# Score tiles of the causal diagonal packed several heads to a PSUM bank, a new stage schedule, and hardware loops unrolled in Python

A Trainium2 kernel in raw Bass, reviewed for correctness before it was run.

## The reference

~~~python
import numpy as np
import jax
import jax.numpy as jnp
def _softmax(x, axis=-1):
    return jax.nn.softmax(x, axis=axis)
def _gelu(x):
    return jax.nn.gelu(x, approximate=True)
def _silu(x):
    return jax.nn.silu(x)
def _sigmoid(x):
    return jax.nn.sigmoid(x)
def _layernorm(x, axis=-1, eps=1e-05):
    m = jnp.mean(x, axis=axis, keepdims=True)
    v = jnp.var(x, axis=axis, keepdims=True)
    return (x - m) / jnp.sqrt(v + eps)
def _scatter_add(tgt, idx, src, axis=0):
    return tgt.at[idx].add(src)
def _segment_sum(src, seg, n):
    return jax.ops.segment_sum(src, seg, n)
kernel_name = 'mk_seq_postln_d1_jaxref_r8_3904c6'
def setup_inputs(seed: int=0):
    np.random.seed(seed)
    _w = jnp.asarray
    def _L0_attn_setup():
        import jax, jax.numpy as jnp
        import numpy as np
        D_MODEL, N_HEADS, BATCH, SEQ = (128, 16, 2, 256)
        def get_freqs(seq, n_dim):
            inv_freq = 1.0 / 10000.0 ** (jnp.arange(0, n_dim, 2, dtype=jnp.float32) / n_dim)
            pos = jnp.arange(seq, dtype=jnp.float32)
            return pos[:, None] * inv_freq[None, :]
        def rope(x, freq):
            cos = jnp.cos(freq)[None, :, None, :]
            sin = jnp.sin(freq)[None, :, None, :]
            x1, x2 = (x[..., ::2], x[..., 1::2])
            r1 = x1 * cos - x2 * sin
            r2 = x1 * sin + x2 * cos
            return jnp.stack([r1, r2], axis=-1).reshape(x.shape)
        key = jax.random.key(seed)
        ks = jax.random.split(key, 5)
        w_scale = 0.01
        return {'x': jax.random.normal(ks[0], (BATCH, SEQ, D_MODEL), dtype=jnp.float32), 'qw': jax.random.normal(ks[1], (D_MODEL, D_MODEL), dtype=jnp.float32) * w_scale, 'kw': jax.random.normal(ks[2], (D_MODEL, D_MODEL), dtype=jnp.float32) * w_scale, 'vw': jax.random.normal(ks[3], (D_MODEL, D_MODEL), dtype=jnp.float32) * w_scale, 'ow': jax.random.normal(ks[4], (D_MODEL, D_MODEL), dtype=jnp.float32) * w_scale}
    _L0_attn_in = _L0_attn_setup()
    def _L0_ffn_setup():
        import jax, jax.numpy as jnp
        import numpy as np
        B, S, D, F, E, K = (4, 256, 128, 512, 4, 2)
        key = jax.random.key(seed)
        k = jax.random.split(key, 6)
        x = jax.random.normal(k[0], (B, S, D), jnp.float32)
        router_w = jax.random.normal(k[1], (D, E), jnp.float32) * D ** (-0.5)
        router_b = jnp.zeros((E,), jnp.float32)
        w1 = jax.random.normal(k[2], (E, D, F), jnp.float32) * 0.02
        w3 = jax.random.normal(k[3], (E, D, F), jnp.float32) * 0.02
        w2 = jax.random.normal(k[4], (E, F, D), jnp.float32) * 0.02
        return {'x': x, 'router_w': router_w, 'router_b': router_b, 'w1': w1, 'w3': w3, 'w2': w2}
    _L0_ffn_in = _L0_ffn_setup()
    _d = {'L0_attn_x': _L0_attn_in['x'], 'L0_attn_qw': _L0_attn_in['qw'], 'L0_attn_kw': _L0_attn_in['kw'], 'L0_attn_vw': _L0_attn_in['vw'], 'L0_attn_ow': _L0_attn_in['ow'], 'L0_ffn_router_w': _L0_ffn_in['router_w'], 'L0_ffn_router_b': _L0_ffn_in['router_b'], 'L0_ffn_w1': _L0_ffn_in['w1'], 'L0_ffn_w3': _L0_ffn_in['w3'], 'L0_ffn_w2': _L0_ffn_in['w2']}
    _x0 = _d['L0_attn_x']
    _d['L0_attn_x'] = jax.random.normal(jax.random.fold_in(jax.random.key(seed), 1), (2, 1024, 128), dtype=_x0.dtype)
    del _x0
    return _d
def reference(L0_attn_x, L0_attn_qw, L0_attn_kw, L0_attn_vw, L0_attn_ow, L0_ffn_router_w, L0_ffn_router_b, L0_ffn_w1, L0_ffn_w3, L0_ffn_w2):
    def _L0_attn_ref(x, qw, kw, vw, ow):
        import jax, jax.numpy as jnp
        import numpy as np
        D_MODEL, N_HEADS, BATCH, SEQ = (128, 16, 2, 256)
        def get_freqs(seq, n_dim):
            inv_freq = 1.0 / 10000.0 ** (jnp.arange(0, n_dim, 2, dtype=jnp.float32) / n_dim)
            pos = jnp.arange(seq, dtype=jnp.float32)
            return pos[:, None] * inv_freq[None, :]
        def rope(x, freq):
            cos = jnp.cos(freq)[None, :, None, :]
            sin = jnp.sin(freq)[None, :, None, :]
            x1, x2 = (x[..., ::2], x[..., 1::2])
            r1 = x1 * cos - x2 * sin
            r2 = x1 * sin + x2 * cos
            return jnp.stack([r1, r2], axis=-1).reshape(x.shape)
        batch, seq, dim = x.shape
        n_heads = N_HEADS
        n_dim = dim // n_heads
        Q = (x @ qw).astype(jnp.float32).reshape(batch, seq, n_heads, n_dim)
        K = (x @ kw).astype(jnp.float32).reshape(batch, seq, n_heads, n_dim)
        V = (x @ vw).astype(jnp.float32).reshape(batch, seq, n_heads, n_dim)
        freq = get_freqs(seq, n_dim)
        Q = rope(Q, freq)
        K = rope(K, freq)
        Q = jnp.transpose(Q, (0, 2, 1, 3))
        K = jnp.transpose(K, (0, 2, 1, 3))
        V = jnp.transpose(V, (0, 2, 1, 3))
        scale = jnp.sqrt(jnp.float32(n_dim))
        score = jnp.einsum('bhqd,bhkd->bhqk', Q, K) / scale
        causal = jnp.tril(jnp.ones((1, 1, seq, seq), dtype=jnp.float32))
        score = score - 10000000000.0 * (1.0 - causal)
        score = score - jnp.max(score, axis=-1, keepdims=True)
        weights = jax.nn.softmax(score, axis=-1)
        attn = jnp.einsum('bhqk,bhkd->bhqd', weights, V)
        merged = jnp.transpose(attn, (0, 2, 1, 3)).reshape(batch, seq, dim)
        return (merged @ ow).astype(x.dtype)
    def _L0_ffn_ref(x, router_w, router_b, w1, w3, w2):
        import jax, jax.numpy as jnp
        import numpy as np
        B, S, D, F, E, K = (4, 256, 128, 512, 4, 2)
        b, s, d = x.shape
        T = b * s
        e = router_w.shape[1]
        xf = x.reshape(T, d)
        logits = xf @ router_w + router_b
        probs = jax.nn.softmax(logits, axis=-1)
        top_p, top_i = jax.lax.top_k(probs, K)
        top_p = top_p / jnp.sum(top_p, axis=-1, keepdims=True)
        gates = jnp.zeros((T, e), xf.dtype).at[jnp.arange(T)[:, None], top_i].add(top_p)
        h = jax.nn.silu(jnp.einsum('td,edf->etf', xf, w1)) * jnp.einsum('td,edf->etf', xf, w3)
        expert_out = jnp.einsum('etf,efd->etd', h, w2)
        out = jnp.einsum('te,etd->td', gates, expert_out)
        return out.reshape(b, s, d)
    x = L0_attn_x
    x = _layernorm(x + _L0_attn_ref(x, L0_attn_qw, L0_attn_kw, L0_attn_vw, L0_attn_ow), axis=-1)
    x = _layernorm(x + _L0_ffn_ref(x, L0_ffn_router_w, L0_ffn_router_b, L0_ffn_w1, L0_ffn_w3, L0_ffn_w2), axis=-1)
    return x
_drawn_inputs = setup_inputs
def setup_inputs(seed=0):
    import zlib
    import numpy as np
    out = dict(_drawn_inputs(seed))
    spreads = {'L0_ffn_router_b': (0.0, 0.8)}
    factors = {'L0_attn_qw': 8.0,
     'L0_attn_kw': 8.0,
     'L0_attn_vw': 8.0,
     'L0_attn_ow': 8.0,
     'L0_ffn_router_w': 8.0,
     'L0_ffn_w1': 6.408,
     'L0_ffn_w3': 6.392,
     'L0_ffn_w2': 6.372}
    for name, (base, spread) in spreads.items():
        noise = np.random.default_rng([zlib.crc32(name.encode()), seed]).standard_normal(out[name].shape)
        drawn = base * np.exp(spread * noise) if base else spread * noise
        out[name] = jnp.asarray(drawn.astype(out[name].dtype))
    for name, factor in factors.items():
        out[name] = (out[name] * factor).astype(out[name].dtype)
    return out
~~~

## The kernel before

This version passed the check below.

Parts that the change does not touch are left out, as marked.

~~~python
from contextlib import ExitStack
import numpy as np
import concourse.bass as bass
from concourse import mybir
F32 = mybir.dt.float32
F32R = mybir.dt.float32r
BF16 = mybir.dt.bfloat16
ALU = mybir.AluOpType
ACT = mybir.ActivationFunctionType
AX = mybir.AxisListType
P = 128
B, S, D = 2, 1024, 128
H = 16
DH = D // H
E, F = 4, 512
T = B * S
EPS = 1e-5
GH = 4
QD = P // GH
NG = H // GH
GROUPS = B * NG
CH = 512
NC = S // CH
CHUNKS = T // CH
TI = CH // P
NB = CH // QD
KT = S // P
QROWS = 3 * DH + 2
KROWS = 3 * DH
MASKED = -1e30
FT = F // P
UNITS = E * FT
S_UNITS = [(0, j, 0) for j in range(CH // QD)]
S_UNITS += [(1, j, half) for j in range(CH // QD, S // QD) for half in range(2)]
T_UNITS = [(c, kt, h) for c in range(NC) for kt in range(TI * (c + 1)) for h in range(GH)]
NS = len(S_UNITS)
NT = len(T_UNITS)
SEG_S = [sum(u[0] == c for u in S_UNITS) for c in range(NC)]
SEG_T = [sum(u[0] == c for u in T_UNITS) for c in range(NC)]
NPV = NT // GH
SB = 3
TB = 3
HB = 4
PB = 3
C_STEPS = 15
C_FROM, C_EVERY = 4, 3
PROJ_FIRST = 6
PROJ_AT = (6, 14, 20)
V_AT = (10, 17, 19)
S_LATE, S_EARLY = 0, 3
MROWS_AT, NORM_AT, MROWS0_AT, NORM0_AT = 5, 12, 19, 25
def stage_plan(with_s, with_t):
    s_units = S_UNITS if with_s else []
    t_units = [(u, 0) for u in T_UNITS[GH:]] if with_t else []
    t_units += [(u, 1) for u in T_UNITS[:GH]] if with_s else []
    def s_work(units):
        return sum(60 + min(CH, QD * (j + 1) - half * CH) for _, j, half in units)
    def t_work(units):
        return sum(60 + CH - P * max(0, kt - TI * c) for (c, kt, _), _ in units)
    plan = []
    done_s = 0
    if not with_t:
        for unit in s_units:
            if done_s in PROJ_AT:
                plan.append(("P", PROJ_FIRST + PROJ_AT.index(done_s)))
            if done_s in V_AT:
                plan.append(("V", 1 + V_AT.index(done_s)))
            plan.append(("S", *unit))
            done_s += 1
            if done_s == SEG_S[0] + 5:
                plan.append(("MROWS", 0))
    for x, ((c, kt, h), ahead) in enumerate(t_units):
        at = T_UNITS.index((c, kt, h)) + NT * ahead
        plan.append(("T", c, kt, h, ahead))
        if not with_s and at >= C_FROM and (at - C_FROM) % C_EVERY == 0 and (at - C_FROM) // C_EVERY < C_STEPS:
            plan.append(("C", (at - C_FROM) // C_EVERY))
        part = min(1, t_work(t_units[S_LATE:x + 1]) / max(1, t_work(t_units[S_LATE:len(t_units) - S_EARLY])))
        while done_s < len(s_units) and s_work(s_units[:done_s + 1]) <= part * s_work(s_units):
            plan.append(("S", *s_units[done_s]))
            done_s += 1
        if h == GH - 1 and with_t and not with_s:
            t = at // GH - 2
            if t >= 0:
                plan.append(("PV", int(t >= TI), t - TI * (t >= TI)))
            if t == TI - 1:
                plan.append(("OCOPY", 0))
        elif h == GH - 1 and with_t:
            if kt >= 1:
                plan.append(("PV", c, kt - 1))
            else:
                before = NC - 1 if ahead else c - 1
                plan.append(("PV", before, TI * (before + 1) - 1))
                plan.append(("OCOPY", before))
        if with_t and at == MROWS_AT:
            plan.append(("MROWS", NC - 1))
        if with_t and at == NORM_AT:
            plan.append(("NORM", NC - 1))
        if with_s and with_t and at == MROWS0_AT:
            plan.append(("MROWS", 0))
        if with_t and at == NORM0_AT:
            plan.append(("NORM", 0))
    assert done_s == len(s_units)
    if not with_s:
        plan += [("PV", NC - 1, KT - 2), ("PV", NC - 1, KT - 1)]
        plan.append(("OCOPY", NC - 1))
        plan.append(("NORM", NC - 1))
    plan.append(("END",))
    uses = iter(range(len(plan)))
    return [(*step, next(uses)) if step[0] in ("MROWS", "NORM") else step for step in plan]
PROLOGUE = stage_plan(True, False)
STEADY = stage_plan(True, True)
LAST = stage_plan(False, True)
SMALL_0 = sum(x[0] in ("MROWS", "NORM") for x in PROLOGUE)
SMALL = sum(x[0] in ("MROWS", "NORM") for x in STEADY)
PIECE = 3 * E * F // (GROUPS - 2)
assert NS % SB == 0 and NT % TB == 0 and NPV % PB == 0
W2_LAG = 3
EO_STEP = FT - 1 + W2_LAG
TR_STEP = Y_STEP = EO_STEP + 1
STAT_STEP = Y_STEP + UNITS - FT + 1
VAR_STEP = RSTD_STEP = STAT_STEP + 1
Z_STEP = VAR_STEP + 1
HEAD = Z_STEP + 1 - UNITS
assert C_STEPS <= UNITS and Y_STEP + UNITS > Z_STEP
def transformer_block(nc, x_tok, x_feat, qw, kw, vw, ow, router_w, router_b, w_all,
                      cos_t, sin_t, ident_d, mask_d, tri_d, out):
    nc.disable_value_cache = True
    ctx = ExitStack()
    with ctx:
        def sb(name, shape, dt=F32):
            return ctx.enter_context(nc.sbuf_tensor(name, shape, dt))
        def sem(name):
            return ctx.enter_context(nc.semaphore(name))
        bank = [ctx.enter_context(nc.psum_tensor(f"bank{i}", [P, CH], F32)) for i in range(8)]
        s_bank, t_bank, o_bank, small_bank = bank[0:3], bank[3:6], bank[6], bank[7]
        q_dram = nc.dram_tensor("q_scratch", (B * H, QROWS, S), F32).ap()
        k_dram = nc.dram_tensor("k_scratch", (B * H, QD, S), F32).ap()
# ... lines 138 to 178 left out
        y_sb, z_sb = (num[:, 2, i, :].rearrange("p (i d) -> p i d", i=TI) for i in range(2))
        ld_proj, ld_v, ld_res, ld_small = (sem(n) for n in ("ld_proj", "ld_v", "ld_res", "ld_small"))
        ld_tab = [sem(f"ld_tab{c}") for c in range(NC)]
        ld_x = [sem(f"ld_x{ch}") for ch in range(CHUNKS)]
        ld_w = sem("ld_w")
        zeros_stored = sem("zeros_stored")
        ops_filled = sem("ops_filled")
        q_loaded = [[sem(f"q_loaded{u}{c}") for c in range(NC)] for u in range(2)]
        k_loaded = [[sem(f"k_loaded{u}{c}") for c in range(NC)] for u in range(2)]
        v_laid = [sem(f"v_laid{u}") for u in range(2)]
        rot_ready, proj_ready, turned, roped_ready, hi_ready, lo_ready = (sem(n) for n in (
            "rot_ready", "proj_ready", "turned", "roped_ready", "hi_ready", "lo_ready"))
        hilo_stored = [sem(f"hilo_stored{i}") for i in range(2)]
        v_proj, v_cleared, v_copied = (sem(n) for n in ("v_proj", "v_cleared", "v_copied"))
        s_ready, s_reduced = sem("s_ready"), sem("s_reduced")
        t_ready, t_exped = sem("t_ready"), sem("t_exped")
        masked, pv_done, o_copied = sem("masked"), sem("pv_done"), sem("o_copied")
        max_split, small_ready, small_read = sem("max_split"), sem("small_ready"), sem("small_read")
        rows_loaded = [sem(f"rows_loaded{c}") for c in range(NC)]
        dve_step, dve_turn, pool_turn = sem("dve_step"), sem("dve_turn"), sem("pool_turn")
        w_split, w_hi_done, small_cast = sem("w_split"), sem("w_hi_done"), sem("small_cast")
        c_mg, c_mgt, c_mgs, c_y, c_var, c_rstd, c_x1, c_x1t, c_hi, c_log, c_lo, c_tanh, c_store, c_top = (
            sem(n) for n in ("c_mg", "c_mgt", "c_mgs", "c_y", "c_var", "c_rstd", "c_x1", "c_x1t",
                             "c_hi", "c_log", "c_lo", "c_tanh", "c_store", "c_top"))
        c_done, c_x1s = sem("c_done"), sem("c_x1s")
        f_ab, f_silu, f_hid, f_hi, f_lo, f_eo, f_tr, f_y = (sem(n) for n in (
            "f_ab", "f_silu", "f_hid", "f_hi", "f_lo", "f_eo", "f_tr", "f_y"))
        f_w2 = sem("f_w2")
        c_step, f_step = sem("c_step"), sem("f_step")
        f_var, f_rstd, f_z = sem("f_var"), sem("f_rstd"), sem("f_z")
        out_stored = sem("out_stored")
        block = ctx.enter_context(nc.Block())
        @block.sync
        def _(sp):
            sp.sem_inc(out_stored, 16)
            for w, i in ((qw, 0), (kw, 2)):
                sp.dma_start(wqk[:, i, :], w).then_inc(ld_proj, 16)
            for ch in range(CHUNKS):
                sp.dma_start(xT[:, ch * CH:(ch + 1) * CH], x_feat[:, ch * CH:(ch + 1) * CH]).then_inc(ld_x[ch], 16)
                if ch < NC:
# ... lines 219 to 282 left out
            def stage(plan, s, u, small, load=False):
                n = s - 1
                v = 1 - u
                for step in plan:
                    if step[0] == "MROWS":
# ... lines 288 to 290 left out
                        for h in range(GH):
                            sp.dma_start(
                                q_op[to][h * QD + KROWS:h * QD + QROWS, c * NB:(c + 1) * NB, h, :].bitcast(F32),
                                max_rows[c][:, h * QD:(h + 1) * QD])\
                                .then_inc(rows_loaded[c], 16)
                    if not load:
                        continue
                    if step == ("T", 1, 0, 0, 0):
                        sp.wait_ge(t_ready, NT * n + SEG_T[0])
                        load_q(s + 1, v, 0)
                    if step == ("T", 1, TI, 0, 0):
                        sp.wait_ge(t_ready, NT * n + SEG_T[0] + TI * GH)
                        load_k(s + 1, v, 0)
                        sp.wait_ge(w_split, 1 + n)
                        sp.dma_start(w_raw[:, :], w_all[:, bass.ds(n * PIECE, PIECE)]).then_inc(ld_w, 16)
                    if step == ("END",):
                        sp.wait_ge(t_ready, NT * n + NT)
                        load_q(s + 1, v, 1)
                        load_k(s + 1, v, 1)
            stage(PROLOGUE, 0, 0, 0)
            with sp.Fori(0, GROUPS // 2 - 1) as i:
                stage(STEADY, i * 2 + 1, 1, i * (2 * SMALL) + SMALL_0, load=True)
                stage(STEADY, i * 2 + 2, 0, i * (2 * SMALL) + SMALL_0 + SMALL, load=True)
            stage(STEADY, GROUPS - 1, 1, SMALL_0 + (GROUPS - 2) * SMALL)
            stage(LAST, GROUPS, 0, SMALL_0 + (GROUPS - 1) * SMALL)
            with sp.Fori(0, CHUNKS) as ch:
                sp.wait_ge(f_z, 1 + ch + 1)
                sp.dma_start(out[bass.ds(ch * CH, CH), :].rearrange("(t p) d -> p t d", p=P), z_sb[:, :, :])\
                    .then_inc(out_stored, 16)
            sp.wait_ge(out_stored, 16 * CHUNKS + 16)
        @block.gpsimd
        def _(pool):
            for credit in (w_split,):
                pool.sem_inc(credit, 1)
            pool.memset(flat[0].bitcast(F32), 0.0).then_inc(ops_filled, 1)
            pool.memset(k_op[0][:, :].bitcast(F32), 1.0).then_inc(ops_filled, 1)
            for n in range(2 * CHUNKS):
                pool.wait_ge(turned, n + 1)
                if n >= 2:
                    pool.wait_ge(lo_ready, n - 1)
                pool.tensor_tensor(roped[:, n % 2, :], by_cos[:, n % 2, :], by_sin[:, n % 2, :], ALU.add)\
                    .then_inc(roped_ready, 1)
            pool.memset(flat[1].bitcast(F32), 0.0).then_inc(ops_filled, 1)
            pool.memset(o_sb[NC - 1][:, :], 1.0).then_inc(ops_filled, 1)
            pool.memset(minus_half[:, :], -0.5).then_inc(ops_filled, 1)
            def lay_v(g, b, u):
                pool.tensor_copy(v_op[u][:, :, :, 0:DH],
                                 v_tok[:, bass.ds(b * KT, KT), bass.ds(g * GH * DH, GH * DH)]
                                 .rearrange("p k (h d) -> p k h d", h=GH)).then_inc(v_laid[u], 1)
            def stage(plan, n, u, split=False):
                for step in plan:
                    if plan is STEADY and step == ("T", 1, 1, 0, 0):
                        pool.wait_ge(pv_done, PB + NPV * n)
                        lay_v((n + 1) % NG, (n + 1) // NG, u)
                    if step[0] == "C":
                        between(0, step[1], first=True)
                    if step[0] != "T":
                        continue
                    _, c, kt, h, ahead = step
                    if kt >= TI * c and h == GH - 1:
                        k = NT * ahead + T_UNITS.index((c, kt, h))
                        off = P * (kt - TI * c)
                        pool.wait_ge(t_exped, TB + NT * n + k + 1)
                        pool.sem_inc(pool_turn, 1)
                        tile = num[:, (k // GH) % PB, :, off:off + P]
                        pool.affine_select(out=tile, in_=tile, compare_op=ALU.is_ge, fill=0.0, base=0,
                                           pattern=[[0, GH], [1, P]], channel_multiplier=-1)\
                            .then_inc(masked, 1)
                    if split and step == ("T", 0, 0, GH - 1, 1):
                        pool.wait_ge(w_hi_done, n + 1)
                        pool.tensor_tensor(w_lo[:, bass.ds(n * PIECE, PIECE)], w_raw[:, :],
                                           w_hi[:, bass.ds(n * PIECE, PIECE)].bitcast(F32), ALU.subtract)\
                            .then_inc(w_split, 1)
            pool.wait_ge(v_cleared, 4)
            pool.wait_ge(v_copied, CHUNKS)
            lay_v(0, 0, 0)
            stage(PROLOGUE, -1, 0)
            with pool.Fori(0, GROUPS // 2 - 1) as i:
                stage(STEADY, i * 2, 1, split=True)
                stage(STEADY, i * 2 + 1, 0, split=True)
            stage(STEADY, GROUPS - 2, 1)
            def between(ch, r, first=False):
                if r == 3:
                    pool.wait_ge(c_var, ch + 1)
                    pool.tensor_tensor(rstd[:, :], veps[:, :], minus_half[:, :], ALU.pow).then_inc(c_rstd, 1)
            def experts(ch, n):
                if 1 <= n <= UNITS:
                    m = n - 1
                    pool.wait_ge(f_hi, ch * UNITS + m + 1)
                    pool.wait_ge(f_w2, ch * UNITS + m + 1)
                    pool.tensor_tensor(hid_lo[:, m % HB, :], hid[:, m % HB, :], hid_hi[:, m % HB, :].bitcast(F32),
                                       ALU.subtract).then_inc(f_lo, 1)
                if n == RSTD_STEP:
                    pool.wait_ge(f_var, ch + 1)
                    pool.tensor_tensor(rstd[:, :], veps[:, :], minus_half[:, :], ALU.pow).then_inc(f_rstd, 1)
            pool.wait_ge(ops_filled, 5)
            stage(LAST, GROUPS - 1, 0)
            for n in range(HEAD):
                experts(0, n)
            with pool.Fori(0, CHUNKS - 1) as i:
                for n in range(HEAD, HEAD + UNITS):
                    if n >= UNITS:
                        experts(i + 1, n - UNITS)
                    experts(i, n)
                    between(i + 1, n - HEAD)
            for n in range(HEAD, Z_STEP + 1):
                experts(CHUNKS - 1, n)
        @block.scalar
        def _(act):
            for credit in (c_hi, c_mgs, c_store, o_copied):
                act.sem_inc(credit, 1)
            act.wait_ge(ld_proj, 32)
            for i in (0, 2):
                pair = wqk[:, i, :].rearrange("p (n two) -> p n two", two=2)
                turn = wqk[:, i + 1, :].rearrange("p (n two) -> p n two", two=2)
                act.activation(turn[:, :, 0], pair[:, :, 1], ACT.Copy, scale=-1.0)
                act.activation(turn[:, :, 1], pair[:, :, 0], ACT.Copy).then_inc(rot_ready, 1)
            def copy_v(ch):
# ... lines 409 to 424 left out
            copy_v(3)
            act.sem_inc(t_exped, TB)
            def stage(plan, n, split=False):
                scale = float(DH) ** -0.5
                for step in plan:
                    if split and step == ("T", 0, 0, 0, 1):
                        act.wait_ge(ld_w, (n + 1) * 16)
                        act.activation(w_hi[:, bass.ds(n * PIECE, PIECE)], w_raw[:, :], ACT.Copy)\
                            .then_inc(w_hi_done, 1)
                    if step[0] == "T":
                        _, c, kt, h, ahead = step
                        k = NT * ahead + T_UNITS.index((c, kt, h))
                        off = P * max(0, kt - TI * c)
                        t = k // GH
                        act.wait_ge(t_ready, NT * n + k + 1)
                        if h == 0:
                            act.wait_ge(pv_done, NPV * n + t + 1)
                        act.activation(num[:, t % PB, h, off:CH], t_bank[k % TB][:, off:CH], ACT.Exp, scale=scale)\
                            .then_inc(t_exped, 1)
                    if step[0] == "OCOPY":
                        c = step[1]
                        act.wait_ge(pv_done, PB + NPV * n + (TI if c == 0 else NPV))
                        act.wait_ge(small_ready, SMALL_0 + SMALL * n + (2 if c == NC - 1 else 0))
                        act.activation(o_sb[c][:, :], o_bank[:, :], ACT.Copy).then_inc(o_copied, 1)
                    if step[0] == "C":
                        between(0, 0, 0, step[1], first=True)
            stage(PROLOGUE, -1)
            with act.Fori(0, GROUPS // 2 - 1) as i:
                stage(STEADY, i * 2, split=True)
                stage(STEADY, i * 2 + 1, split=True)
            stage(STEADY, GROUPS - 2)
            def between(ch, b, c, r, first=False):
                turns = bank[0] if first else bank[7]
                if r == 0:
                    act.wait_ge(small_read, SMALL_0 + (GROUPS - first) * SMALL)
                    act.wait_ge(c_mgt, 1 + ch)
                    act.activation(mg_w[:, :].rearrange("p (i g r) -> p i g r", i=TI, g=NG),
# ... lines 462 to 488 left out
            def experts_silu(ch, n):
                if n < UNITS:
                    act.wait_ge(f_ab, ch * UNITS + n + 1)
                    act.wait_ge(f_hid, ch * UNITS + n + 1)
                    act.activation(silu_sb[:, n % 2, :], bank[2 * (n % 2)][:, :], ACT.Silu).then_inc(f_silu, 1)
                if n >= EO_STEP and (n - EO_STEP) % FT == 0 and n < EO_STEP + UNITS:
                    e = (n - EO_STEP) // FT
                    act.wait_ge(f_w2, ch * UNITS + (FT * (e + 1) + HB))
                    act.wait_ge(f_tr, ch * E + e + 1)
                    act.activation(eo_sb[:, e % 2, :], bank[4 + e % 2][:, :], ACT.Copy).then_inc(f_eo, 1)
            stage(LAST, GROUPS - 1)
            act.sem_inc(f_eo, 2)
            for n in range(HEAD):
                experts_hi(0, n)
                experts_silu(0, n)
            with act.Fori(0, CHUNKS - 1) as i:
                for n in range(HEAD, HEAD + UNITS):
                    experts_hi(i, n)
                    if n >= UNITS:
                        experts_hi(i + 1, n - UNITS)
                    between(i + 1, (i + 1) // NC, (i + 1) % NC, n - HEAD)
                    experts_silu(i, n)
                    if n >= UNITS:
                        experts_silu(i + 1, n - UNITS)
            for n in range(HEAD, Z_STEP + 1):
                experts_hi(CHUNKS - 1, n)
                experts_silu(CHUNKS - 1, n)
        @block.vector
        def _(dve):
            for credit in (c_lo, c_done, c_x1, c_top, f_y, f_z):
                dve.sem_inc(credit, 1)
            steps = [0]
            def step_done(ins, looped=None):
                steps[0] += 1
                ins.then_inc(dve_step, 1)
                dve.wait_ge(dve_step, steps[0])
            dve.sem_inc(s_reduced, SB)
            dve.sem_inc(f_hid, 2)
# ... lines 527 to 555 left out
            def split_max(s, c, chain):
                m = CH // QD
                js = slice(c * m, (c + 1) * m)
                top_m = maxima[:, 0, js]
                dve.wait_ge(s_reduced, SB + NS * s + sum(SEG_S[:c + 1]))
                if c > 0:
                    dve.tensor_tensor(top_m, maxima[:, 0, js], maxima[:, 1, js], ALU.max).then_inc(dve_step, 1)
                    dve.wait_ge(dve_step, chain + 1)
                    chain = chain + 1
                dve.tensor_scalar(neg_max[c][:, 0:m].bitcast(F32R), top_m, -1.0, None, ALU.mult).then_inc(dve_step, 1)
                dve.wait_ge(dve_step, chain + 1)
                dve.scalar_tensor_tensor(neg_max[c][:, m:2 * m].bitcast(F32R), top_m, -1.0, neg_max[c][:, 0:m],
                                         ALU.mult, ALU.subtract).then_inc(max_split, 1)
            def stage(plan, s, chain, small):
                done = 0
                for step in plan:
                    if step[0] == "S":
# ... lines 573 to 575 left out
                        width = min(CH, QD * (j + 1) - lo)
                        dve.wait_ge(s_ready, NS * s + k + 1)
                        dve.tensor_reduce(maxima[:, half, j:j + 1], s_bank[k % SB][:, 0:width], AX.X, ALU.max)\
                            .then_inc(s_reduced, 1)
# ... lines 580 to 588 left out
                    if step[0] == "MROWS":
                        _, c, use = step
                        dve.wait_ge(small_ready, small + use + 1)
                        dve.tensor_copy(max_rows[c][:, :], small_bank[0:2 * CH // QD, 0:P]).then_inc(small_read, 1)
                    if step[0] == "NORM":
                        _, c, use = step
                        slot = s - 1 if c == NC - 1 and use < SMALL - 1 else s
                        view = small_bank[:, :].rearrange("p (i h r) -> p i h r", i=TI, h=GH)
                        dve.wait_ge(small_ready, small + use + 1)
                        dve.reciprocal(rden[:, :, :], view[:, :, :, DH]).then_inc(dve_step, 1)
                        dve.wait_ge(dve_step, chain + 1)
                        chain = chain + 1
                        dve.tensor_tensor(
# ... lines 602 to 604 left out
                            ALU.mult).then_inc(small_read, 1)
                    if step[0] == "C":
                        between(0, step[1], first=True)
            CHAIN_0, CHAIN = 3, 3 + NC
            base = steps[0]
            stage(PROLOGUE, 0, base, 0)
            with dve.Fori(0, GROUPS // 2 - 1) as i:
                for u in range(2):
                    stage(STEADY, i * 2 + (1 + u), i * (2 * CHAIN) + (base + CHAIN_0 + u * CHAIN),
                          i * (2 * SMALL) + (SMALL_0 + u * SMALL))
            stage(STEADY, GROUPS - 1, base + CHAIN_0 + (GROUPS - 2) * CHAIN, SMALL_0 + (GROUPS - 2) * SMALL)
            last_base = base + CHAIN_0 + (GROUPS - 1) * CHAIN
            def statistics(src, step_sem):
                for i in range(TI):
                    dve.bn_stats(stats[:, i, :], src(i)).then_inc(step_sem, 1)
            def variance(step_sem, chain, var_sem):
                for i in range(TI):
                    dve.wait_ge(step_sem, chain + (i + 1))
                    dve.sem_inc(dve_turn, 1)
                    dve.bn_aggr(mv[:, i, :], stats[:, i, :]).then_inc(step_sem, 1)
                dve.wait_ge(step_sem, chain + 2 * TI)
                dve.tensor_scalar(veps[:, :], mv[:, :, 1], EPS, None, ALU.add).then_inc(var_sem, 1)
            def normalise(src, dst, done_sem):
                for i in range(TI):
                    ins = dve.tensor_scalar(dst(i), src(i), mv[:, i, 0:1], rstd[:, i:i + 1], ALU.subtract, ALU.mult)
                ins.then_inc(done_sem, 1)
            def between(ch, r, first=False):
                C_CHAIN = 1 + 2 * TI + 12
                turns = bank[0] if first else bank[7]
                def then(ins, k):
                    ins.then_inc(c_step, 1)
# ... lines 636 to 687 left out
            def experts(ch, n):
# ... lines 689 to 693 left out
                if n >= Y_STEP and (n - Y_STEP) % FT == 0 and n < Y_STEP + UNITS:
# ... lines 695 to 700 left out
                    for i in range(TI):
                        before = y_sb[:, i, :] if e else \
                            x1[:, bass.ds(ch * TI + i, 1), :].rearrange("p i d -> p (i d)")
                        ins = dve.scalar_tensor_tensor(
                            y_sb[:, i, :], bank[6][:, i * D:(i + 1) * D],
                            gates[:, bass.ds(ch * TI + i, 1), e:e + 1].rearrange("p i e -> p (i e)"),
                            before, ALU.mult, ALU.add)
                    ins.then_inc(f_y, 1)
                if n == STAT_STEP:
# ... lines 710 to 716 left out
                    normalise(lambda i: y_sb[:, i, :], lambda i: z_sb[:, i, :], f_z)
            dve.wait_ge(ld_small, 16 * 6)
            dve.wait_ge(ld_res, 16)
            stage(LAST, GROUPS, last_base, SMALL_0 + (GROUPS - 1) * SMALL)
            for n in range(HEAD):
                experts(0, n)
            with dve.Fori(0, CHUNKS - 1) as i:
                for n in range(HEAD, HEAD + UNITS):
                    if n >= UNITS:
                        experts(i + 1, n - UNITS)
                    experts(i, n)
                    between(i + 1, n - HEAD)
            for n in range(HEAD, Z_STEP + 1):
                experts(CHUNKS - 1, n)
        @block.tensor
        def _(pe):
            for credit in (c_mgt, c_y, c_log, c_x1t):
                pe.sem_inc(credit, 1)
            pe.wait_ge(rot_ready, 2)
            def project(n):
                ch, is_k = divmod(n, 2)
                if n >= 2:
                    pe.wait_ge(turned, n - 1)
                if not is_k:
                    pe.wait_ge(ld_x[ch], 16)
                for turn in range(2):
# ... lines 743 to 761 left out
            def stage(plan, s, u, turn_u, turn_v, small):
# ... lines 763 to 769 left out
                for step in plan:
                    if step[0] == "S":
# ... lines 772 to 777 left out
                        diagonal = QD * (j + 1) - lo <= CH
                        pe.wait_ge(s_reduced, NS * s + k + 1)
                        ins = pe.matmul(s_bank[k % SB][:, 0:width], q_op[u][:, j, :, :].rearrange("p h q -> p (h q)"),
                                        k_op[u][:, lo:lo + width], start=True, stop=not diagonal)
                        if diagonal:
                            ins = pe.matmul(s_bank[k % SB][:, width - QD:width], ident_b[:, :], mask_b[:, :],
                                            start=False, stop=True)
                        ins.then_inc(s_ready, 1)
                    if step[0] == "P":
                        if step[1] + 1 < 2 * CHUNKS:
                            project(step[1] + 1)
                        else:
                            pe.wait_ge(turned, step[1])
                    if step[0] == "V":
                        project_v(step[1])
                    if plan is PROLOGUE and step == ("T", 0, 0, 0, 1):
                        pe.wait_ge(v_copied, CHUNKS)
                    if step[0] == "T":
                        _, c, kt, h, ahead = step
                        w = u if ahead else v
                        k = NT * ahead + T_UNITS.index((c, kt, h))
                        off = P * max(0, kt - TI * c)
                        once(rows_loaded[c], (n + ahead + 1) * (16 * GH), ("m", c, ahead))
                        pe.wait_ge(t_exped, NT * n + k + 1)
                        pe.matmul(t_bank[k % TB][:, off:CH].rearrange("p (j q) -> p j q", q=QD),
                                  k_op[w][:, kt * P:(kt + 1) * P],
                                  q_op[w][:, c * NB + off // QD:(c + 1) * NB, h, :], start=True, stop=True)\
                            .then_inc(t_ready, 1)
                    if step[0] == "PV":
                        _, c, kt = step
                        t = kt + (TI if c > 0 else 0)
                        off = P * max(0, kt - TI * c)
                        once(v_laid[v], turn_v, "v")
                        if kt == 0:
                            pe.wait_ge(o_copied, 1 + NC * n + c)
                        pe.wait_ge(t_exped, TB + NT * n + GH * (t + 1))
                        if kt >= TI * c:
                            pe.wait_ge(masked, NC * TI * n + kt + 1)
                        for h in range(GH):
                            ins = pe.matmul(o_bank[h * QD:(h + 1) * QD, off:CH], v_op[v][:, kt, h, :],
                                            num[:, t % PB, h, off:CH], start=kt == 0, stop=kt == TI * (c + 1) - 1,
                                            tile_position=(0, h * QD))
                        ins.then_inc(pv_done, 1)
                    if step[0] == "MROWS":
                        _, c, use = step
                        g = s if (c == 0 or plan is PROLOGUE) else n
                        pe.wait_ge(max_split, NC * g + c + 1)
                        pe.wait_ge(small_read, small + use)
                        pe.transpose(small_bank[0:2 * CH // QD, 0:P], neg_max[c][:, :], ident[:, :])\
                            .then_inc(small_ready, 1)
                    if step[0] == "NORM":
                        _, c, use = step
                        mine = c == 0 or use == SMALL - 1
                        pe.wait_ge(o_copied, 1 + NC * n + ((c + 1) if mine else 0))
                        pe.wait_ge(small_read, small + use)
                        for i in range(TI):
                            ins = pe.transpose(small_bank[:, i * P:(i + 1) * P], o_sb[c][:, i * P:(i + 1) * P],
                                               ident[:, :])
                        ins.then_inc(small_ready, 1)
                    if step[0] == "C":
                        between(0, step[1] - 1, first=True)
            stage(PROLOGUE, 0, 0, 1, 0, 0)
            pe.wait_ge(ops_filled, 5)
            with pe.Fori(0, GROUPS // 2 - 1) as i:
                stage(STEADY, i * 2 + 1, 1, i + 1, i + 1, i * (2 * SMALL) + SMALL_0)
                stage(STEADY, i * 2 + 2, 0, i + 2, i + 1, i * (2 * SMALL) + (SMALL_0 + SMALL))
            stage(STEADY, GROUPS - 1, 1, GROUPS // 2, GROUPS // 2, SMALL_0 + (GROUPS - 2) * SMALL)
            def between(ch, r, first=False):
                turns = bank[0] if first else bank[7]
                if r == 0:
                    pe.wait_ge(c_mg, ch + 1)
# ... lines 849 to 852 left out
                if r == 1:
                    pe.wait_ge(c_mgs, 1 + ch + 1)
                    for i in range(TI):
                        ins = pe.matmul(turns[:, i * D:(i + 1) * D], mg_t[:, i * P:(i + 1) * P], wo[:, :],
                                        start=True, stop=True)
                    ins.then_inc(c_y, 1)
                if r == 6:
# ... lines 860 to 869 left out
            def experts(ch, n):
# ... lines 871 to 880 left out
                if W2_LAG <= n < UNITS + W2_LAG:
# ... lines 882 to 890 left out
                    ins.then_inc(f_w2, 1)
                if n >= TR_STEP and (n - TR_STEP) % FT == 0 and n < TR_STEP + UNITS:
                    e = (n - TR_STEP) // FT
                    pe.wait_ge(f_eo, ch * E + e + 1 + 2)
# ... lines 895 to 898 left out
                    ins.then_inc(f_tr, 1)
            pe.wait_ge(s_reduced, SB + NS * GROUPS)
            pe.wait_ge(w_split, 1 + GROUPS - 2)
            pe.wait_ge(ld_small, 16 * 6)
            stage(LAST, GROUPS, 0, 0, GROUPS // 2, SMALL_0 + (GROUPS - 1) * SMALL)
            pe.wait_ge(c_top, 2)
            pe.sem_inc(f_w2, HB)
            pe.sem_inc(f_tr, 2)
            for n in range(HEAD):
                experts(0, n)
            pe.wait_ge(small_read, SMALL_0 + GROUPS * SMALL)
            with pe.Fori(0, CHUNKS - 1) as i:
                for n in range(HEAD, HEAD + UNITS):
                    if n >= UNITS:
                        experts(i + 1, n - UNITS)
                    experts(i, n)
                    between(i + 1, n - HEAD)
            for n in range(HEAD, Z_STEP + 1):
                experts(CHUNKS - 1, n)
def kernel(**inputs):
    import concourse.bacc as bacc
    from concourse.bass_utils import run_bass_kernel_spmd
    x = np.ascontiguousarray(inputs["L0_attn_x"])
# ... lines 922 to 941 left out
    args = [nc.dram_tensor(f"in_{n}", a.shape, mybir.dt.from_np(a.dtype), kind="ExternalInput").ap()
            for n, a in arrays.items()]
    out = nc.dram_tensor("out_tokens", (T, D), F32, kind="ExternalOutput").ap()
# ... lines 945 to 948 left out
~~~

## The change

The transposed-score units on the causal diagonal use only part of a PSUM bank. The change packs two or four heads into one matmul and one exp where the live width is 256 or 128 columns, which cuts the units per group from 48 to 38. The stage plan is rebuilt around a table of cumulative unit counts (`T_END`), with explicit lags for the PV products and new positions for the small transposes and the interleaved post-attention steps. All `Fori` loops become Python loops, so bank indices and wait values are constants, and two helper semaphores go away.

~~~diff
--- before.py
+++ after.py
@@ -31,33 +31,40 @@
 FT = F // P
 UNITS = E * FT
 S_UNITS = [(0, j, 0) for j in range(CH // QD)]
 S_UNITS += [(1, j, half) for j in range(CH // QD, S // QD) for half in range(2)]
-T_UNITS = [(c, kt, h) for c in range(NC) for kt in range(TI * (c + 1)) for h in range(GH)]
+def t_off(c, kt):
+    return P * max(0, kt - TI * c)
+def t_heads(c, kt):
+    return CH // (CH - t_off(c, kt))
+T_TILES = [(c, kt) for c in range(NC) for kt in range(TI * (c + 1))]
+T_UNITS = [(c, kt, h) for c, kt in T_TILES for h in range(0, GH, t_heads(c, kt))]
+T_END = [sum(u[:2] in T_TILES[:t + 1] for u in T_UNITS) for t in range(len(T_TILES))]
 NS = len(S_UNITS)
 NT = len(T_UNITS)
 SEG_S = [sum(u[0] == c for u in S_UNITS) for c in range(NC)]
 SEG_T = [sum(u[0] == c for u in T_UNITS) for c in range(NC)]
-NPV = NT // GH
+NPV = len(T_TILES)
 SB = 3
 TB = 3
 HB = 4
 PB = 3
 C_STEPS = 15
-C_FROM, C_EVERY = 4, 3
+C_AT = [4 + (5 * r) // 2 for r in range(15)]
 PROJ_FIRST = 6
 PROJ_AT = (6, 14, 20)
 V_AT = (10, 17, 19)
 S_LATE, S_EARLY = 0, 3
-MROWS_AT, NORM_AT, MROWS0_AT, NORM0_AT = 5, 12, 19, 25
+MROWS_AT, NORM_AT, MROWS0_AT, NORM0_AT = 5, 9, 18, 21
+PV_LAG, PV_LAG_LAST = 3, 6
 def stage_plan(with_s, with_t):
     s_units = S_UNITS if with_s else []
-    t_units = [(u, 0) for u in T_UNITS[GH:]] if with_t else []
-    t_units += [(u, 1) for u in T_UNITS[:GH]] if with_s else []
+    t_units = [(u, 0) for u in T_UNITS[T_END[0]:]] if with_t else []
+    t_units += [(u, 1) for u in T_UNITS[:T_END[0]]] if with_s else []
     def s_work(units):
         return sum(60 + min(CH, QD * (j + 1) - half * CH) for _, j, half in units)
     def t_work(units):
-        return sum(60 + CH - P * max(0, kt - TI * c) for (c, kt, _), _ in units)
+        return sum(60 + t_heads(c, kt) * (CH - t_off(c, kt)) for (c, kt, _), _ in units)
     plan = []
     done_s = 0
     if not with_t:
         for unit in s_units:
@@ -68,30 +75,23 @@
             plan.append(("S", *unit))
             done_s += 1
             if done_s == SEG_S[0] + 5:
                 plan.append(("MROWS", 0))
+    lag = PV_LAG if with_s else PV_LAG_LAST
+    def pv(t):
+        c, kt = T_TILES[t]
+        return [("PV", c, kt)] + ([("OCOPY", c)] if kt == TI * (c + 1) - 1 else [])
     for x, ((c, kt, h), ahead) in enumerate(t_units):
         at = T_UNITS.index((c, kt, h)) + NT * ahead
         plan.append(("T", c, kt, h, ahead))
-        if not with_s and at >= C_FROM and (at - C_FROM) % C_EVERY == 0 and (at - C_FROM) // C_EVERY < C_STEPS:
-            plan.append(("C", (at - C_FROM) // C_EVERY))
+        if not with_s and at in C_AT:
+            plan.append(("C", C_AT.index(at)))
         part = min(1, t_work(t_units[S_LATE:x + 1]) / max(1, t_work(t_units[S_LATE:len(t_units) - S_EARLY])))
         while done_s < len(s_units) and s_work(s_units[:done_s + 1]) <= part * s_work(s_units):
             plan.append(("S", *s_units[done_s]))
             done_s += 1
-        if h == GH - 1 and with_t and not with_s:
-            t = at // GH - 2
-            if t >= 0:
-                plan.append(("PV", int(t >= TI), t - TI * (t >= TI)))
-            if t == TI - 1:
-                plan.append(("OCOPY", 0))
-        elif h == GH - 1 and with_t:
-            if kt >= 1:
-                plan.append(("PV", c, kt - 1))
-            else:
-                before = NC - 1 if ahead else c - 1
-                plan.append(("PV", before, TI * (before + 1) - 1))
-                plan.append(("OCOPY", before))
+        if with_t and at - lag + 1 in T_END:
+            plan += pv(T_END.index(at - lag + 1))
         if with_t and at == MROWS_AT:
             plan.append(("MROWS", NC - 1))
         if with_t and at == NORM_AT:
             plan.append(("NORM", NC - 1))
@@ -100,10 +100,11 @@
         if with_t and at == NORM0_AT:
             plan.append(("NORM", 0))
     assert done_s == len(s_units)
     if not with_s:
-        plan += [("PV", NC - 1, KT - 2), ("PV", NC - 1, KT - 1)]
-        plan.append(("OCOPY", NC - 1))
+        for t in range(NPV):
+            if T_END[t] + lag > NT:
+                plan += pv(t)
         plan.append(("NORM", NC - 1))
     plan.append(("END",))
     uses = iter(range(len(plan)))
     return [(*step, next(uses)) if step[0] in ("MROWS", "NORM") else step for step in plan]
@@ -112,9 +113,9 @@
 LAST = stage_plan(False, True)
 SMALL_0 = sum(x[0] in ("MROWS", "NORM") for x in PROLOGUE)
 SMALL = sum(x[0] in ("MROWS", "NORM") for x in STEADY)
 PIECE = 3 * E * F // (GROUPS - 2)
-assert NS % SB == 0 and NT % TB == 0 and NPV % PB == 0
+assert NS % SB == 0 and NPV % PB == 0
 W2_LAG = 3
 EO_STEP = FT - 1 + W2_LAG
 TR_STEP = Y_STEP = EO_STEP + 1
 STAT_STEP = Y_STEP + UNITS - FT + 1
@@ -194,9 +195,9 @@
         t_ready, t_exped = sem("t_ready"), sem("t_exped")
         masked, pv_done, o_copied = sem("masked"), sem("pv_done"), sem("o_copied")
         max_split, small_ready, small_read = sem("max_split"), sem("small_ready"), sem("small_read")
         rows_loaded = [sem(f"rows_loaded{c}") for c in range(NC)]
-        dve_step, dve_turn, pool_turn = sem("dve_step"), sem("dve_turn"), sem("pool_turn")
+        dve_step = sem("dve_step")
         w_split, w_hi_done, small_cast = sem("w_split"), sem("w_hi_done"), sem("small_cast")
         c_mg, c_mgt, c_mgs, c_y, c_var, c_rstd, c_x1, c_x1t, c_hi, c_log, c_lo, c_tanh, c_store, c_top = (
             sem(n) for n in ("c_mg", "c_mgt", "c_mgs", "c_y", "c_var", "c_rstd", "c_x1", "c_x1t",
                              "c_hi", "c_log", "c_lo", "c_tanh", "c_store", "c_top"))
@@ -307,14 +308,14 @@
                         sp.wait_ge(t_ready, NT * n + NT)
                         load_q(s + 1, v, 1)
                         load_k(s + 1, v, 1)
             stage(PROLOGUE, 0, 0, 0)
-            with sp.Fori(0, GROUPS // 2 - 1) as i:
+            for i in range(0, GROUPS // 2 - 1):
                 stage(STEADY, i * 2 + 1, 1, i * (2 * SMALL) + SMALL_0, load=True)
                 stage(STEADY, i * 2 + 2, 0, i * (2 * SMALL) + SMALL_0 + SMALL, load=True)
             stage(STEADY, GROUPS - 1, 1, SMALL_0 + (GROUPS - 2) * SMALL)
             stage(LAST, GROUPS, 0, SMALL_0 + (GROUPS - 1) * SMALL)
-            with sp.Fori(0, CHUNKS) as ch:
+            for ch in range(0, CHUNKS):
                 sp.wait_ge(f_z, 1 + ch + 1)
                 sp.dma_start(out[bass.ds(ch * CH, CH), :].rearrange("(t p) d -> p t d", p=P), z_sb[:, :, :])\
                     .then_inc(out_stored, 16)
             sp.wait_ge(out_stored, 16 * CHUNKS + 16)
@@ -346,14 +347,13 @@
                         between(0, step[1], first=True)
                     if step[0] != "T":
                         continue
                     _, c, kt, h, ahead = step
-                    if kt >= TI * c and h == GH - 1:
-                        k = NT * ahead + T_UNITS.index((c, kt, h))
-                        off = P * (kt - TI * c)
-                        pool.wait_ge(t_exped, TB + NT * n + k + 1)
-                        pool.sem_inc(pool_turn, 1)
-                        tile = num[:, (k // GH) % PB, :, off:off + P]
+                    if kt >= TI * c and h + t_heads(c, kt) == GH:
+                        t = T_TILES.index((c, kt))
+                        off = t_off(c, kt)
+                        pool.wait_ge(t_exped, TB + NT * (n + ahead) + T_END[t])
+                        tile = num[:, t % PB, :, off:off + P]
                         pool.affine_select(out=tile, in_=tile, compare_op=ALU.is_ge, fill=0.0, base=0,
                                            pattern=[[0, GH], [1, P]], channel_multiplier=-1)\
                             .then_inc(masked, 1)
                     if split and step == ("T", 0, 0, GH - 1, 1):
@@ -364,9 +364,9 @@
             pool.wait_ge(v_cleared, 4)
             pool.wait_ge(v_copied, CHUNKS)
             lay_v(0, 0, 0)
             stage(PROLOGUE, -1, 0)
-            with pool.Fori(0, GROUPS // 2 - 1) as i:
+            for i in range(0, GROUPS // 2 - 1):
                 stage(STEADY, i * 2, 1, split=True)
                 stage(STEADY, i * 2 + 1, 0, split=True)
             stage(STEADY, GROUPS - 2, 1)
             def between(ch, r, first=False):
@@ -386,9 +386,9 @@
             pool.wait_ge(ops_filled, 5)
             stage(LAST, GROUPS - 1, 0)
             for n in range(HEAD):
                 experts(0, n)
-            with pool.Fori(0, CHUNKS - 1) as i:
+            for i in range(0, CHUNKS - 1):
                 for n in range(HEAD, HEAD + UNITS):
                     if n >= UNITS:
                         experts(i + 1, n - UNITS)
                     experts(i, n)
@@ -432,25 +432,26 @@
                         act.activation(w_hi[:, bass.ds(n * PIECE, PIECE)], w_raw[:, :], ACT.Copy)\
                             .then_inc(w_hi_done, 1)
                     if step[0] == "T":
                         _, c, kt, h, ahead = step
-                        k = NT * ahead + T_UNITS.index((c, kt, h))
-                        off = P * max(0, kt - TI * c)
-                        t = k // GH
-                        act.wait_ge(t_ready, NT * n + k + 1)
+                        k = NT * (n + ahead) + T_UNITS.index((c, kt, h))
+                        t = NPV * ahead + T_TILES.index((c, kt))
+                        off, heads = t_off(c, kt), t_heads(c, kt)
+                        act.wait_ge(t_ready, k + 1)
                         if h == 0:
                             act.wait_ge(pv_done, NPV * n + t + 1)
-                        act.activation(num[:, t % PB, h, off:CH], t_bank[k % TB][:, off:CH], ACT.Exp, scale=scale)\
-                            .then_inc(t_exped, 1)
+                        act.activation(num[:, t % PB, h:h + heads, off:CH],
+                                       t_bank[k % TB][:, 0:heads * (CH - off)].rearrange("p (h t) -> p h t", h=heads),
+                                       ACT.Exp, scale=scale).then_inc(t_exped, 1)
                     if step[0] == "OCOPY":
                         c = step[1]
                         act.wait_ge(pv_done, PB + NPV * n + (TI if c == 0 else NPV))
                         act.wait_ge(small_ready, SMALL_0 + SMALL * n + (2 if c == NC - 1 else 0))
                         act.activation(o_sb[c][:, :], o_bank[:, :], ACT.Copy).then_inc(o_copied, 1)
                     if step[0] == "C":
                         between(0, 0, 0, step[1], first=True)
             stage(PROLOGUE, -1)
-            with act.Fori(0, GROUPS // 2 - 1) as i:
+            for i in range(0, GROUPS // 2 - 1):
                 stage(STEADY, i * 2, split=True)
                 stage(STEADY, i * 2 + 1, split=True)
             stage(STEADY, GROUPS - 2)
             def between(ch, b, c, r, first=False):
@@ -500,9 +501,9 @@
             act.sem_inc(f_eo, 2)
             for n in range(HEAD):
                 experts_hi(0, n)
                 experts_silu(0, n)
-            with act.Fori(0, CHUNKS - 1) as i:
+            for i in range(0, CHUNKS - 1):
                 for n in range(HEAD, HEAD + UNITS):
                     experts_hi(i, n)
                     if n >= UNITS:
                         experts_hi(i + 1, n - UNITS)
@@ -607,9 +608,9 @@
                         between(0, step[1], first=True)
             CHAIN_0, CHAIN = 3, 3 + NC
             base = steps[0]
             stage(PROLOGUE, 0, base, 0)
-            with dve.Fori(0, GROUPS // 2 - 1) as i:
+            for i in range(0, GROUPS // 2 - 1):
                 for u in range(2):
                     stage(STEADY, i * 2 + (1 + u), i * (2 * CHAIN) + (base + CHAIN_0 + u * CHAIN),
                           i * (2 * SMALL) + (SMALL_0 + u * SMALL))
             stage(STEADY, GROUPS - 1, base + CHAIN_0 + (GROUPS - 2) * CHAIN, SMALL_0 + (GROUPS - 2) * SMALL)
@@ -619,9 +620,8 @@
                     dve.bn_stats(stats[:, i, :], src(i)).then_inc(step_sem, 1)
             def variance(step_sem, chain, var_sem):
                 for i in range(TI):
                     dve.wait_ge(step_sem, chain + (i + 1))
-                    dve.sem_inc(dve_turn, 1)
                     dve.bn_aggr(mv[:, i, :], stats[:, i, :]).then_inc(step_sem, 1)
                 dve.wait_ge(step_sem, chain + 2 * TI)
                 dve.tensor_scalar(veps[:, :], mv[:, :, 1], EPS, None, ALU.add).then_inc(var_sem, 1)
             def normalise(src, dst, done_sem):
@@ -719,9 +719,9 @@
             dve.wait_ge(ld_res, 16)
             stage(LAST, GROUPS, last_base, SMALL_0 + (GROUPS - 1) * SMALL)
             for n in range(HEAD):
                 experts(0, n)
-            with dve.Fori(0, CHUNKS - 1) as i:
+            for i in range(0, CHUNKS - 1):
                 for n in range(HEAD, HEAD + UNITS):
                     if n >= UNITS:
                         experts(i + 1, n - UNITS)
                     experts(i, n)
@@ -794,24 +794,25 @@
                         pe.wait_ge(v_copied, CHUNKS)
                     if step[0] == "T":
                         _, c, kt, h, ahead = step
                         w = u if ahead else v
-                        k = NT * ahead + T_UNITS.index((c, kt, h))
-                        off = P * max(0, kt - TI * c)
+                        k = NT * (n + ahead) + T_UNITS.index((c, kt, h))
+                        off, heads = t_off(c, kt), t_heads(c, kt)
                         once(rows_loaded[c], (n + ahead + 1) * (16 * GH), ("m", c, ahead))
-                        pe.wait_ge(t_exped, NT * n + k + 1)
-                        pe.matmul(t_bank[k % TB][:, off:CH].rearrange("p (j q) -> p j q", q=QD),
+                        pe.wait_ge(t_exped, k + 1)
+                        pe.matmul(t_bank[k % TB][:, 0:heads * (CH - off)].rearrange("p (h j q) -> p h j q", h=heads, q=QD),
                                   k_op[w][:, kt * P:(kt + 1) * P],
-                                  q_op[w][:, c * NB + off // QD:(c + 1) * NB, h, :], start=True, stop=True)\
+                                  q_op[w][:, c * NB + off // QD:(c + 1) * NB, h:h + heads, :]
+                                  .rearrange("p j h q -> p h j q"), start=True, stop=True)\
                             .then_inc(t_ready, 1)
                     if step[0] == "PV":
                         _, c, kt = step
                         t = kt + (TI if c > 0 else 0)
-                        off = P * max(0, kt - TI * c)
+                        off = t_off(c, kt)
                         once(v_laid[v], turn_v, "v")
                         if kt == 0:
                             pe.wait_ge(o_copied, 1 + NC * n + c)
-                        pe.wait_ge(t_exped, TB + NT * n + GH * (t + 1))
+                        pe.wait_ge(t_exped, TB + NT * n + T_END[t])
                         if kt >= TI * c:
                             pe.wait_ge(masked, NC * TI * n + kt + 1)
                         for h in range(GH):
                             ins = pe.matmul(o_bank[h * QD:(h + 1) * QD, off:CH], v_op[v][:, kt, h, :],
@@ -837,9 +838,9 @@
                     if step[0] == "C":
                         between(0, step[1] - 1, first=True)
             stage(PROLOGUE, 0, 0, 1, 0, 0)
             pe.wait_ge(ops_filled, 5)
-            with pe.Fori(0, GROUPS // 2 - 1) as i:
+            for i in range(0, GROUPS // 2 - 1):
                 stage(STEADY, i * 2 + 1, 1, i + 1, i + 1, i * (2 * SMALL) + SMALL_0)
                 stage(STEADY, i * 2 + 2, 0, i + 2, i + 1, i * (2 * SMALL) + (SMALL_0 + SMALL))
             stage(STEADY, GROUPS - 1, 1, GROUPS // 2, GROUPS // 2, SMALL_0 + (GROUPS - 2) * SMALL)
             def between(ch, r, first=False):
@@ -906,9 +907,9 @@
             pe.sem_inc(f_tr, 2)
             for n in range(HEAD):
                 experts(0, n)
             pe.wait_ge(small_read, SMALL_0 + GROUPS * SMALL)
-            with pe.Fori(0, CHUNKS - 1) as i:
+            for i in range(0, CHUNKS - 1):
                 for n in range(HEAD, HEAD + UNITS):
                     if n >= UNITS:
                         experts(i + 1, n - UNITS)
                     experts(i, n)
~~~

## The check

The check is the build for the chip, then a run in the instruction-level simulator with its race detector on. The run must end, and the outputs must be finite and agree with the reference within bounds. The ways it can end:

A. it passes
B. a data race: two accesses to the same memory (SBUF, PSUM or DRAM) that nothing orders, a PSUM bank conflict among them
C. a semaphore race: a wait that different increments can meet, or an increment or clear that is not ordered with a wait and can change what the wait sees
D. deadlock or hang: instructions wait on each other for ever, whether the build finds the cycle, the simulator stops, or the run times out
E. NaN or inf turns up in an output or on the way
F. wrong values: finite, but they differ from the reference by more than the check allows
G. a read of memory that was never written or still holds another tile's data, or an access out of bounds
H. the build refuses the kernel: no space, an operand or instruction that the hardware rules do not allow, or a check of the builder such as low-precision accumulation
I. the chip stops the program with an error

## The review, before the run

**Unit counts.** `t_heads` gives 1, 1, 2, 4 for offsets 0, 128, 256, 384. The c=0 tiles hold 4+4+2+1 = 11 units and the c=1 tiles hold 20+4+2+1 = 27, so NT = 38. `T_END` is 4, 8, 10, 11, 15, 19, 23, 27, 31, 35, 37, 38, and NPV = 12.

**t_bank.** 38 is not a multiple of TB = 3, but `k = NT * (n + ahead) + T_UNITS.index(...)` is now global on both PE and ACT. PE waits `t_exped >= k + 1` with a credit of 3, so exp k-3 has released the bank. ACT waits `t_ready >= k + 1`. Safe.

**Layout.** PE writes columns in order (h, j, q), and ACT reads them as `"p (h t) -> p h t"` into `num[:, t % PB, h:h + heads, off:CH]`. Widths are 512, 384, 2×256 and 4×128, so each fits one bank. The moving operand has three free dimensions, which looks legal.

**num slots.** Every tile begins at h = 0, where ACT waits `pv_done >= NPV * n + t + 1`. Since 12 % 3 = 0, PE, ACT and Pool agree on `t % PB`.

**Masks.** Pool waits `TB + NT * (n + ahead) + T_END[t]`. It makes eight masks per group, which matches PE's `NC * TI * n + kt + 1`.

**PV order.** In STEADY, PV 0 to 11 fall after units 6, 10, 12, 13, 17, 21, 25, 29, 33, 37, 39 and 40, so all are inside the stage. In LAST the lag of 6 requires adjacent tile pairs to hold at least 3 units. The tightest pair is 2+1 = 3: PV 1 follows unit 13, and unit 14 needs exp 11. This just works. The tail loop adds tiles 9, 10 and 11.

**Small bank.** The order of uses is still MROWS 1, NORM 1, MROWS 0, NORM 0. At unit 18, 24 S units are already issued. The prologue's MROWS 0 sits after 21, so the wait on `max_split` can be met. OCOPY 0 comes after unit 13, or 16 in LAST, before NORM 0 at 21.

**SP loads.** `SEG_T[0]` = 11, and `SEG_T[0] + TI * GH` = 27 covers T(1, 0..3). Safe.

**Unrolling.** Register values become Python ints, and `bass.ds` accepts them. The removed `dve_turn` and `pool_turn` have no visible waiter.

**Interleaved C steps: least trusted.** The old rule placed step r at 4 + 3r, the last at 46, inside the old 48 units. The new list is `C_AT = [4 + (5 * r) // 2 for r in range(15)]`: 4, 6, 9, 11, 14, 16, 19, 21, 24, 26, 29, 31, 34, 36, 39. LAST has no ahead units, so `at` runs only from 4 to 37. The test `if not with_s and at in C_AT` never meets 39, and `("C", 14)` is never emitted. Nothing asserts that all `C_STEPS` = 15 steps are in the plan, and no tail adds the missing one.

For chunk 0, ACT, DVE and Pool therefore never run `between(0, ..., 14)`, and PE never runs r = 13. The bodies for late r are hidden. By data flow, the last steps should be the DVE gate computation that follows the logits and tanh. The later chunks still run every r through `n - HEAD`.

If r = 14 holds work, chunk 0 lacks increments. PE's `pe.wait_ge(c_top, 2)`, a DVE wait for finished gates, or the next chunk's `c_step` chain (`C_CHAIN` = 21 per chunk) would then wait for a count that never arrives. DVE is in order, so the other engines stall behind it. If the gates were read without such a wait, NaN would appear instead. The change survives only if r = 14 is empty, which `C_STEPS = 15` makes less likely.

**Numerics.** The same products and exps are computed, so no new rounding arises.

Chances: A 0.30, B 0.04, C 0.02, D 0.52, E 0.04, F 0.02, G 0.03, H 0.02, I 0.01.

Forecast: D

## The result

The version read memory that it had not written, or went out of bounds.

~~~text
RuntimeError: Attempt to read data for sbuf tensor gates (id: 63) accessed memory that's uninitialized
~~~

## The repair

A later version passed the same check. Against the failing version:

~~~diff
--- before.py
+++ after.py
@@ -43,19 +43,19 @@
 NT = len(T_UNITS)
 SEG_S = [sum(u[0] == c for u in S_UNITS) for c in range(NC)]
 SEG_T = [sum(u[0] == c for u in T_UNITS) for c in range(NC)]
 NPV = len(T_TILES)
 SB = 3
 TB = 3
 HB = 4
 PB = 3
 C_STEPS = 15
-C_AT = [4 + (5 * r) // 2 for r in range(15)]
+C_AT = [4 + (7 * r) // 3 for r in range(C_STEPS)]
 PROJ_FIRST = 6
 PROJ_AT = (6, 14, 20)
 V_AT = (10, 17, 19)
 S_LATE, S_EARLY = 0, 3
 MROWS_AT, NORM_AT, MROWS0_AT, NORM0_AT = 5, 9, 18, 21
 PV_LAG, PV_LAG_LAST = 3, 6
 def stage_plan(with_s, with_t):
     s_units = S_UNITS if with_s else []
     t_units = [(u, 0) for u in T_UNITS[T_END[0]:]] if with_t else []
~~~

## Why

**The fault.** The post-attention work of chunk 0 is cut into `C_STEPS = 15` steps that `stage_plan` mixes into the LAST plan. After the change a step is emitted only by

`if not with_s and at in C_AT:`

with `C_AT = [4 + (5 * r) // 2 for r in range(15)]`. The values are 4, 6, 9, 11, 14, 16, 19, 21, 24, 26, 29, 31, 34, 36 and 39.

**The range of `at`.** The same change packs heads on the diagonal. The c=0 tiles hold 4 + 4 + 2 + 1 = 11 units and the c=1 tiles 16 + 11 = 27, so NT falls from 48 to 38. LAST is built with `with_s` false. Its list is `T_UNITS[T_END[0]:]` with no ahead units, so `at` runs from 4 to 37. Position 39 is never met and `("C", 14)` is left out of the plan without a complaint. The old rule put that step at 4 + 3 × 14 = 46, inside a range that ended at 47.

**What is lost.** For chunk 0, the scalar, vector and Pool engines skip `between(0, ...)` for r = 14. The tensor engine calls `between(0, step[1] - 1, first=True)`, so it skips r = 13. Pool's printed `between` acts only at r = 3 and loses nothing. The later chunks run `between(i + 1, n - HEAD)` over 16 values of r and lose nothing.

**How the message arises.** The vector engine's `experts` uses `gates[:, bass.ds(ch * TI + i, 1), e:e + 1]` as a per-partition scalar. For `ch` = 0 the middle index of `gates` runs from 0 to 3. With FT = 4, UNITS = 16 and W2_LAG = 3, EO_STEP is 6, Y_STEP is 7, Z_STEP is 22 and HEAD is 23 − 16 = 7. The first such read is therefore at n = 7 in the first trip (i = 0) of the chunk loop.

In that trip `experts(i, n)` stands before `between(i + 1, n - HEAD)`. The vector engine meets the unwritten gates before it enters chunk 1's steps. The tool reports `gates` as read while uninitialised.

**The repair.** One line changes: `C_AT = [4 + (7 * r) // 3 for r in range(C_STEPS)]`. It gives 4, 6, 8, 11, 13, 15, 18, 20, 22, 25, 27, 29, 32, 34 and 36. All are distinct and none exceeds 37, so all 15 steps are emitted and the missing work runs. This is a cure: nothing is memset and no check is weakened. Writing `range(C_STEPS)` for `range(15)` changes no value. The earlier positions of most other steps come with the new slope; leaving the first 14 and moving only the last from 39 to 37 would also emit every step, not run. Nothing yet asserts that every step lands in the plan.

The repair leaves the head packing, the layout of `t_bank`, the PV lags, the unrolled loops and the dropped semaphores as they were. They passed in that later version.

**Not settled.** The body of r = 14 on the vector engine is among the omitted lines, so which instruction writes `gates` is inferred. The message names the tensor and not the reader. The read quoted above is the only one printed, but an omitted line could read `gates` earlier. Which step increments `c_top` is not printed either; the wait `pe.wait_ge(c_top, 2)` did not stop the run before this read.

## On a chip

Yes, it would do harm. By the code, chunk 0's tokens (the first 512) would be combined with whatever bytes lie in `gates`, so those rows would be wrong, and a missing increment from the skipped step might also stall a later chunk. This rests on the code; what those bytes would hold on the chip is not shown.

## The review in hindsight

The review found the cause exactly: `C_AT` ends at 39, `at` ends at 37, and `("C", 14)` is never emitted. It also named the gate computation as the work most likely lost. The wrong step was the consequence: it forecast D at 0.52, gave G 0.03, and filed an unguarded read under NaN with "If the gates were read without such a wait, NaN would appear instead." A read of memory that was never written is case G in its own right.

It assumed that some wait would meet the missing count first, without placing the first reader in code order. The printed lines allow that. The one printed reader of `gates` is on the vector engine, at Y_STEP = 7 = HEAD, and `experts(i, n)` comes before `between(i + 1, n - HEAD)`. A wait in chunk 1's `between` on the vector engine could therefore bite only after that read. The `c_top` wait could not be closed from the print, since the increment that must follow the printed credit of 1 is in omitted lines, and no blame falls there.

## What to carry to other kernels

When a change shortens a list of units, recompute every table of positions that is matched against it: compare the largest entry with the last index that really occurs. A membership test such as `at in C_AT` can drop a step silently, so assert that every step was emitted exactly once. When a step is found missing, list the first consumer of its data and the first wait on its counts in each engine's code order; the one that the run reaches first, counting stalls that pass from one engine to another, points to how the program fails.
